# Splitting the per-head score maxima into high and low parts: work shared between VectorE and GpSimd for the later head pairs

A Trainium2 kernel in raw Bass, reviewed for correctness before it was run.

## The reference

~~~python
import numpy as np
import jax
import jax.numpy as jnp
def _softmax(x, axis=-1):
    return jax.nn.softmax(x, axis=axis)
def _gelu(x):
    return jax.nn.gelu(x, approximate=True)
def _silu(x):
    return jax.nn.silu(x)
def _sigmoid(x):
    return jax.nn.sigmoid(x)
def _layernorm(x, axis=-1, eps=1e-05):
    m = jnp.mean(x, axis=axis, keepdims=True)
    v = jnp.var(x, axis=axis, keepdims=True)
    return (x - m) / jnp.sqrt(v + eps)
def _scatter_add(tgt, idx, src, axis=0):
    return tgt.at[idx].add(src)
def _segment_sum(src, seg, n):
    return jax.ops.segment_sum(src, seg, n)
kernel_name = 'mk_recurrent_d1_jaxref_r4_ee35cf'
def setup_inputs(seed: int=0):
    np.random.seed(seed)
    _w = jnp.asarray
    def _L0_attn_setup():
        import jax, jax.numpy as jnp
        import numpy as np
        N_HEADS = 16
        ROPE_BASE = 10000.0
        def _rope(x):
            B, L, H, Dh = x.shape
            half = Dh // 2
            inv_freq = 1.0 / ROPE_BASE ** (jnp.arange(0, half, dtype=jnp.float32) / half)
            ang = jnp.arange(L, dtype=jnp.float32)[:, None] * inv_freq[None, :]
            cos = jnp.concatenate([jnp.cos(ang), jnp.cos(ang)], axis=-1).astype(x.dtype)
            sin = jnp.concatenate([jnp.sin(ang), jnp.sin(ang)], axis=-1).astype(x.dtype)
            cos = cos[None, :, None, :]
            sin = sin[None, :, None, :]
            x1, x2 = (x[..., :half], x[..., half:])
            rot = jnp.concatenate([-x2, x1], axis=-1)
            return x * cos + rot * sin
        key = jax.random.key(seed)
        k1, k2, k3 = jax.random.split(key, 3)
        B, L, D = (2, 512, 256)
        x = jax.random.normal(k1, (B, L, D), dtype=jnp.float32)
        w_qkv = jax.random.normal(k2, (3 * D, D), dtype=jnp.float32) * D ** (-0.5)
        w_out = jax.random.normal(k3, (D, D), dtype=jnp.float32) * D ** (-0.5)
        return {'x': x, 'w_qkv': w_qkv, 'w_out': w_out}
    _L0_attn_in = _L0_attn_setup()
    def _L0_ffn_setup():
        import jax, jax.numpy as jnp
        import numpy as np
        B, S, H, E, D = (4, 1024, 256, 8, 64)
        key = jax.random.key(seed)
        k0, k1, k2, k3, k4 = jax.random.split(key, 5)
        scale_h = 1.0 / np.sqrt(H)
        scale_d = 1.0 / np.sqrt(D)
        return {'x': jax.random.normal(k0, (B, S, H), dtype=jnp.float32), 'gate_w': jax.random.normal(k1, (E, H), dtype=jnp.float32) * scale_h, 'wg': jax.random.normal(k2, (E, H, D), dtype=jnp.float32) * scale_h, 'wu': jax.random.normal(k3, (E, H, D), dtype=jnp.float32) * scale_h, 'wd': jax.random.normal(k4, (E, D, H), dtype=jnp.float32) * scale_d}
    _L0_ffn_in = _L0_ffn_setup()
    _d = {'L0_attn_x': _L0_attn_in['x'], 'L0_attn_w_qkv': _L0_attn_in['w_qkv'], 'L0_attn_w_out': _L0_attn_in['w_out'], 'L0_ffn_gate_w': _L0_ffn_in['gate_w'], 'L0_ffn_wg': _L0_ffn_in['wg'], 'L0_ffn_wu': _L0_ffn_in['wu'], 'L0_ffn_wd': _L0_ffn_in['wd']}
    _x0 = _d['L0_attn_x']
    _d['L0_attn_x'] = jax.random.normal(jax.random.fold_in(jax.random.key(seed), 1), (2, 2048, 256), dtype=_x0.dtype)
    del _x0
    return _d
def reference(L0_attn_x, L0_attn_w_qkv, L0_attn_w_out, L0_ffn_gate_w, L0_ffn_wg, L0_ffn_wu, L0_ffn_wd):
    def _L0_attn_ref(x, w_qkv, w_out):
        import jax, jax.numpy as jnp
        import numpy as np
        N_HEADS = 16
        ROPE_BASE = 10000.0
        def _rope(x):
            B, L, H, Dh = x.shape
            half = Dh // 2
            inv_freq = 1.0 / ROPE_BASE ** (jnp.arange(0, half, dtype=jnp.float32) / half)
            ang = jnp.arange(L, dtype=jnp.float32)[:, None] * inv_freq[None, :]
            cos = jnp.concatenate([jnp.cos(ang), jnp.cos(ang)], axis=-1).astype(x.dtype)
            sin = jnp.concatenate([jnp.sin(ang), jnp.sin(ang)], axis=-1).astype(x.dtype)
            cos = cos[None, :, None, :]
            sin = sin[None, :, None, :]
            x1, x2 = (x[..., :half], x[..., half:])
            rot = jnp.concatenate([-x2, x1], axis=-1)
            return x * cos + rot * sin
        B, L, D = x.shape
        H = N_HEADS
        Dh = D // H
        qkv = jnp.einsum('bld,ed->ble', x, w_qkv)
        q, k, v = jnp.split(qkv, 3, axis=-1)
        q = q.reshape(B, L, H, Dh)
        k = k.reshape(B, L, H, Dh)
        v = v.reshape(B, L, H, Dh)
        q = _rope(q)
        k = _rope(k)
        scale = 1.0 / jnp.sqrt(jnp.asarray(Dh, dtype=x.dtype))
        scores = jnp.einsum('blhd,bmhd->bhlm', q, k) * scale
        attn = jax.nn.softmax(scores, axis=-1)
        out = jnp.einsum('bhlm,bmhd->blhd', attn, v).reshape(B, L, D)
        return jnp.einsum('bld,ed->ble', out, w_out)
    def _L0_ffn_ref(x, gate_w, wg, wu, wd):
        import jax, jax.numpy as jnp
        import numpy as np
        B, S, H, E, D = (4, 1024, 256, 8, 64)
        b, s, h = x.shape
        xf = x.reshape(-1, h)
        logits = jnp.einsum('th,eh->te', xf, gate_w)
        expert_idx = jnp.argmax(logits, axis=-1)
        onehot = jax.nn.one_hot(expert_idx, gate_w.shape[0], dtype=x.dtype)
        g = jnp.einsum('th,ehd->etd', xf, wg)
        u = jnp.einsum('th,ehd->etd', xf, wu)
        inter = jnp.square(jax.nn.relu(g)) * u
        inter = inter * onehot.T[:, :, None]
        out = jnp.einsum('etd,edh->th', inter, wd)
        return out.reshape(b, s, h)
    x = L0_attn_x
    xn = _layernorm(x, axis=-1)
    s = _L0_attn_ref(xn, L0_attn_w_qkv, L0_attn_w_out)
    g = _silu(_L0_ffn_ref(xn, L0_ffn_gate_w, L0_ffn_wg, L0_ffn_wu, L0_ffn_wd))
    x = x + s * g
    return x
_drawn_inputs = setup_inputs
def setup_inputs(seed=0):
    import zlib
    import numpy as np
    out = dict(_drawn_inputs(seed))
    spreads = {}
    factors = {}
    for name, (base, spread) in spreads.items():
        noise = np.random.default_rng([zlib.crc32(name.encode()), seed]).standard_normal(out[name].shape)
        drawn = base * np.exp(spread * noise) if base else spread * noise
        out[name] = jnp.asarray(drawn.astype(out[name].dtype))
    for name, factor in factors.items():
        out[name] = (out[name] * factor).astype(out[name].dtype)
    return out
~~~

## The kernel before

This version passed the check below.

Parts that the change does not touch are left out, as marked.

~~~python
import concourse.bass as bass
from concourse import mybir
from contextlib import ExitStack
def layer_kernel(nc, x_in, w_in, wout_in, wg_in, wu_in, wd_in, rope_in, ident_in, rank_in, out):
    F32, BF16, F32R = mybir.dt.float32, mybir.dt.bfloat16, mybir.dt.float32r
    ALU, ACT, AX = mybir.AluOpType, mybir.ActivationFunctionType, mybir.AxisListType
    B, L, D = 2, 2048, 256
    H, DH = 16, 16
    E, DE = 8, 64
    P = 128
    NT = B * L // P
    GT = 4
    NG = NT // GT
    W = GT * P
    KC = D // P
    KB = L // P
    XCUT = (0, GT, 2 * GT, 4 * GT, NT)
    LAG = 2
    HB = KB // 2
    UNITS = {t: ((t - HB - 6, 0),) for t in range(HB + 6, 2 * HB + 6)}
    late = [(q, 1) for q in range(HB)] + [(q, u) for q in range(HB, KB) for u in range(2)]
    UNITS.update({NT + LAG - 12 + i: tuple(late[2 * i:2 * i + 2]) for i in range(12)})
    NU = 2 * KB
    NF = NT + E - 1
    ZR = 3
    FG = 3
    TBS, EB, YB = (0, 5), 1, 6
    def y_bank(i):
        return YB + i % 2 if i < NF - 1 else TBS[0]
    XB = 4
    XR = 3
    SC = 11
    FB = 3
    FP = 8
    NE = -(-NF // FP) * FP
    NF2 = -(-NF // 2)
    QK = 2 * D
    VG = D + E
    NPART = 2
    KR = 3 * DH
    KS = KR + NPART
    ABASE = 64
    HM = 2 * KC
    NM = NPART * HM
    NH = B * H
    QT = L // W
    SCALE = DH ** -0.5
    EPS = 1e-5
    NC = B * KC
    NR = 4
    CP = NH // 2 // NC
    LOADS = 6
    CUTS = 4
    NBB = 3
    SPIN = 4
    WARM = 20
    PVB = 3
    AB = 4
    AHEAD = KB + 6
    GROUPS = ((0, 1), (1, 2), (2, 4))
    GROUP_OF = (0, 1, 2, 2)
    ROUND = 2 * 4
# ... lines 63 to 65 left out
    with ctx:
        def sb(name, shape, dt=F32):
            return ctx.enter_context(nc.sbuf_tensor(name, shape, dt))
        def sem(name):
            return ctx.enter_context(nc.semaphore(name))
        parts_d = nc.dram_tensor("parts_d", (NPART, 2, B * D, L), F32, kind="Internal").ap()
        onum_d = nc.dram_tensor("onum_d", (B * D, L), F32, kind="Internal").ap()
        orec_d = nc.dram_tensor("orec_d", (NH, L), F32, kind="Internal").ap()
        xs_d = nc.dram_tensor("xs_d", (NF * P, D), F32, kind="Internal").ap()
        ys_d = nc.dram_tensor("ys_d", (NF * P, D), F32, kind="Internal").ap()
# ... lines 76 to 90 left out
        ARENA = 18800
# ... lines 92 to 116 left out
        GROUPS_END = at[0]
# ... lines 118 to 120 left out
        HEADS_AT = at[0]
# ... lines 122 to 152 left out
        zeros_at = at[0]
        zeros = cut([ZR, D])
        after_zeros, at[0] = at[0], zeros_at
        hit = cut([NT, E])
        won = cut([NT, E])
        best_l = cut([NT])
        pos_f = cut([NT])
        expert_f = cut([NE])
        ends = [cut([2 * E]) for _ in range(2)]
        off = cut([E])
        assert at[0] <= after_zeros
        at[0] = after_zeros
        held = [cut([KB + NT, E]) for _ in range(2)]
        past_end = held[1].rearrange("p t e -> p (t e)")[:, 0:NE * (E - 1)].rearrange("p (i e) -> p i e", e=E - 1)
        own_b = cut([E], BF16)
        counts = cut([2 * E])
        tile_no = cut([NE])
        places = cut([FP])
        pos = cut([NT]).bitcast(mybir.dt.int32)
        expert = cut([NE // FP]).bitcast(mybir.dt.int32)
        packed_f = cut([NE // FP])
        ps = ctx.enter_context(nc.psum_tensor("ps", [P, 8, 512], F32))
        def bank_b(i):
            return ps[:, i, :].bitcast(BF16)
        x_loaded = [sem(f"x_loaded{i}") for i in range(len(XCUT) - 1)]
        ident_loaded = sem("ident_loaded")
        first_loaded = sem("first_loaded")
        weights_loaded = sem("weights_loaded")
        stats_done = sem("stats_done")
        dve_step = sem("dve_step")
        var_ready = sem("var_ready")
        std_ready = sem("std_ready")
        norm_ready = sem("norm_ready")
        xn_ready = sem("xn_ready")
        xt_done = sem("xt_done")
        xt_out = sem("xt_out")
        qkv_done = sem("qkv_done")
        qkv_out = sem("qkv_out")
        rotated = sem("rotated")
        rope_done = sem("rope_done")
        pt_done = sem("pt_done")
        hi_out = sem("hi_out")
        pt_out = sem("pt_out")
# ... lines 196 to 213 left out
        relu_done = sem("relu_done")
        hu_ready = sem("hu_ready")
        inter_ready = sem("inter_ready")
        inter_turned = sem("inter_turned")
        inter_out = sem("inter_out")
        down_staged = sem("down_staged")
        y_done = sem("y_done")
        y_out = sem("y_out")
        y_stored = [sem(f"y_stored{i}") for i in range(XR)]
        gate_ready = sem("gate_ready")
        first_ones = sem("first_ones")
        turn_ready = sem("turn_ready")
        table_set = sem("table_set")
        consts_ready = sem("consts_ready")
        a_loaded = [sem(f"a_loaded{i}") for i in range(2)]
        half_loaded = sem("half_loaded")
        e_scored = sem("e_scored")
        e_reduced = sem("e_reduced")
        a_scored = [sem(f"a_scored{i}") for i in range(len(GROUPS))]
        a_reduced = [sem(f"a_reduced{i}") for i in range(len(GROUPS))]
        mrow_ready = sem("mrow_ready")
        shift_loaded = [sem(f"shift_loaded{i}") for i in range(2)]
        loaded = [sem(f"loaded{i}") for i in range(2)]
        scored = [sem(f"scored{i}") for i in range(8)]
        exp_done = [sem(f"exp_done{i}") for i in range(8)]
        pv_done = [sem(f"pv_done{i}") for i in range(2)]
        v_staged = [sem(f"v_staged{i}") for i in range(2)]
        o_out = [sem(f"o_out{i}") for i in range(2)]
        o_stored = [sem(f"o_stored{i}") for i in range(2)]
        spread_in = [sem(f"spread_in{i}") for i in range(2)]
        rec_ready = [sem(f"rec_ready{i}") for i in range(2)]
        rec_stored = [sem(f"rec_stored{i}") for i in range(2)]
        chunk_loaded = sem("chunk_loaded")
        chunk_weighed = sem("chunk_weighed")
        last_weighed = sem("last_weighed")
        last_stored = sem("last_stored")
        x_back = sem("x_back")
        sums_spread = sem("sums_spread")
        sum_rows_ready = sem("sum_rows_ready")
        proj_done = sem("proj_done")
        res_ready = [sem(f"res_ready{i}") for i in range(NR)]
        res_stored = [sem(f"res_stored{i}") for i in range(NR)]
        PSTORES = 16 * NPART * 2
        NW = 2
        NP = NH // 2
        BENDS = (25, 89)
# ... lines 260 to 265 left out
        BANKS = banks_of_pair()
        assert BANKS[:NBB] == [BANKS[(n - NBB) % len(BANKS)] for n in range(NBB)]
        PAIR_BUSES = [BANKS.count(i) for i in range(NBB)]
        NB2 = KB // 2
        ENDT = KB // 2
        SETUP_STEPS = 7 * (len(XCUT) - 1)
        from_one = [*pv_done, *exp_done, *o_out, *o_stored, *a_reduced, *spread_in, *rec_stored]
        counters_set = sem("counters_set")
        def past(n):
            return n + 1
        def place_in_pair(s, kb, c):
            return (s * KB + kb) * QT + c
        LAST_BANKS = [(4, 5, 6, 7, 0, 1, 2)[n % 7] for n in range(KB * QT)]
# ... lines 279 to 291 left out
        block = ctx.enter_context(nc.Block())
        def stack_loads(eng, head, qstack, kstack, base, done, cols=slice(0, L)):
            rows = bass.ds(head * DH, DH)
            for i, (q_part, k_part) in enumerate(((0, 0), (0, 1), (1, 0))):
# ... lines 296 to 299 left out
        def _(sp):
# ... lines 301 to 307 left out
            for p in range(NT // 2):
# ... lines 309 to 330 left out
                if p == NT // 4 + 2:
                    stack_loads(sp, 1, qs[1], ks[1], 0, loaded[1])
            def load_a(head, s):
                stack_loads(sp, head, qs[s], ks[s], ABASE, a_loaded[s])
            def load(head, s):
                stack_loads(sp, head, qs[s], ks[s], 0, loaded[s])
            def shift(head, s):
                sp.wait_ge(mrow_ready, head + 1)
                for q in range(4):
                    sp.dma_start(qs[s][KR:KS, :].rearrange("a (t q i) -> a t q i", q=4, i=32)[:, :, q, :],
                                 mrow[32 * q:32 * (q + 1), :]).then_inc(shift_loaded[s], 16)
                    if isinstance(head, int) and head == NH - 1:
                        sp.dma_start(qs[s][ABASE + KR:ABASE + KS, :].rearrange("a (t q i) -> a t q i", q=4, i=32)[:, :, q, :],
                                     mrow[32 * q:32 * (q + 1), :]).then_inc(shift_loaded[s], 16)
            def store_sums(head, s, pi):
                sp.wait_ge(o_out[s], past(pi + 1))
                sp.wait_ge(rec_stored[s], past(pi * 16))
                sp.dma_start(spread[s], osb[s][0:P:32, :]).then_inc(spread_in[s], 16)
                for c in range(QT):
                    sp.dma_start(onum_d[bass.ds(head * DH, DH), c * W:(c + 1) * W],
                                 osb[s][32 * c + 1:32 * c + 1 + DH, :]).then_inc(o_stored[s], 16)
            def store_inverse(head, s, pi):
                sp.wait_ge(rec_ready[s], pi + 1 + s)
                sp.dma_start(orec_d[bass.ds(head, 1), :].rearrange("h (c t) -> (h c) t", t=L // P),
                             spread[s]).then_inc(rec_stored[s], 16)
            def store_last():
                sp.wait_ge(last_weighed, 1)
                for c in range(QT):
                    sp.dma_start(onum[P - DH:P, NC - 1, c * W:(c + 1) * W],
                                 osb[1][32 * c + 1:32 * c + 1 + DH, :]).then_inc(last_stored, 16)
            def load_head(head, s):
                rows, m = slice(P - 2 * DH, P - DH), NC - 1
                sp.wait_ge(o_stored[s], past(16 * QT * NP))
                sp.dma_start(onum[rows, m, :], onum_d[head * DH:(head + 1) * DH, :]).then_inc(chunk_loaded, 16)
                sp.wait_ge(rec_stored[s], past(16 * NP))
                src = orec_d[head:head + 1, :].unsqueeze(1).to_broadcast([1, DH, L])
                sp.dma_start(orec[rows, :], src).then_inc(chunk_loaded, 16)
            def load_chunk(m, p0, p1):
# ... lines 369 to 372 left out
                for s in range(2):
                    sp.wait_ge(o_stored[s], past(16 * QT * (m * CP + p1)))
                sp.dma_start(onum[rows, m, :], onum_d[m * P + rows.start:m * P + rows.stop, :]).then_inc(chunk_loaded, 16)
                for s in range(2):
                    sp.wait_ge(rec_stored[s], past(16 * (m * CP + p1)))
                src = orec_d[heads, :].unsqueeze(1).to_broadcast([(p1 - p0) * 2, DH, L])
                sp.dma_start(orec[rows, :], src).then_inc(chunk_loaded, 16)
# ... lines 380 to 411 left out
            def pair(pi, between=None):
                for s in range(2):
# ... lines 414 to 426 left out
                    if known and n == NH - 2:
                        for i in range(2):
                            sp.wait_ge(pv_done[i], past((NH - 1) * NB2))
                        sp.dma_start(x_sb[:, 0:KB, :], x_v[:, 0:KB, :]).then_inc(x_back, 16)
                    if not known or n + 2 < NH:
# ... lines 432 to 443 left out
            for m in range(NC):
# ... lines 445 to 447 left out
                if m == 0:
                    for i in range(XR):
                        sp.wait_ge(y_stored[i], 16 * len(range(i, NF // FG, XR)))
                if not peeled:
                    load_chunk(m, 0, CP)
# ... lines 453 to 459 left out
        def _(act):
# ... lines 461 to 469 left out
            def normal(t):
                if t % GT == 0:
                    act.wait_ge(norm_ready, max(k for k in range(len(XCUT) - 1) if XCUT[k] <= t) + 1)
                ins = nc.scalar.activation(gate[:, t, :], x_sb[:, t, :], ACT.Identity, bias=shift_x[:, t:t + 1],
                                           scale=rstd[:, t:t + 1])
# ... lines 475 to 525 left out
            def sums_out(s, pi):
                act.wait_ge(pv_done[1], past(pi * KB + (s + 1) * NB2))
                act.wait_ge(spread_in[s], past(pi * 16))
                act.wait_ge(o_stored[s], past(pi * (16 * QT)))
                nc.scalar.copy(osb[s], ps[:, PVB, :]).then_inc(o_out[s], 1)
            def turned_out(i):
# ... lines 532 to 535 left out
            def experts():
# ... lines 537 to 556 left out
                nc.scalar.activation(table_in[:, 1:2], table_in[:, 0:1], ACT.Exp)
            def exps(pi, s, first):
                for kb in range(KB):
                    slots = 2 if last_head(pi, s) and kb >= 2 else len(prob)
                    if not (isinstance(pi, int) and pi * 2 * KB + s * KB + kb < slots):
                        act.wait_ge(pv_done[kb % 2], past(pi * KB + (s * NB2 + kb // 2 + 1 - slots // 2)))
                    for c in range(QT):
                        bank = b_bank(pi, s, kb, c)
# ... lines 565 to 592 left out
        def _(dve):
            base, count = [0], [0]
            def link(ins, wait=True):
                count[0] += 1
                ins.then_inc(dve_step, 1)
                if wait:
                    dve.wait_ge(dve_step, base[0] + count[0])
            def statistics(lo, hi):
                for t in range(lo, hi):
                    nc.vector.bn_stats(stats[:, t, :], x_sb[:, t, :]).then_inc(stats_done, 1)
            def moments(k):
# ... lines 604 to 611 left out
                nc.vector.scalar_tensor_tensor(out=tmp[:, 2, ts], in0=tmp[:, 0, ts], scalar=0.25, in1=tmp[:, 1, ts],
                                               op0=ALU.mult, op1=ALU.add).then_inc(var_ready, 1)
            def inverse(k):
                ts = slice(XCUT[k], XCUT[k + 1])
# ... lines 616 to 647 left out
            def low_part(t):
# ... lines 649 to 651 left out
                nc.vector.tensor_tensor(pst[p % 2][:, HM:NM, here].bitcast(F32R),
                                        ps[:, 5, :].rearrange("p (m t) -> p m t", m=HM),
                                        pst[p % 2][:, 0:HM, here], ALU.subtract).then_inc(pt_out, 1)
            def reduce_early(n, t, u):
                dve.wait_ge(e_scored, n + 1)
                nc.vector.tensor_reduce(most_early[:, t, u:u + 1], ps[:, 6:8, :], AX.XY, ALU.max).then_inc(e_reduced, 1)
            early = [0]
            def early_maximum(slot, i):
# ... lines 660 to 687 left out
            def reduce(t, head_slot, tile, u):
                lo, hi = GROUPS[u]
                dve.wait_ge(a_scored[u], t + (1 - KB))
                if hi - lo == 1:
                    nc.vector.tensor_reduce(most[head_slot][:, tile, u:u + 1], ps[:, AB + lo, :], AX.X,
                                            ALU.max).then_inc(a_reduced[u], 1)
                else:
                    nc.vector.tensor_reduce(most[head_slot][:, tile, u:u + 1], ps[:, AB + lo:AB + hi, :], AX.XY,
                                            ALU.max).then_inc(a_reduced[u], 1)
            def cut_maxima(k, head, head_slot, slot_before=None, uses=None):
                if k == 0:
                    if isinstance(head, int) and head == 0:
                        dve.wait_ge(e_reduced, NU)
                    else:
                        for u in range(len(GROUPS)):
                            dve.wait_ge(a_reduced[u], past(head * KB))
                    parts = most_early if isinstance(head, int) and head == 0 else most[head_slot]
                    link(nc.vector.tensor_reduce(best_m, parts, AX.X, ALU.max), wait=False)
                else:
                    dve.wait_ge(dve_step, base[0] + count[0])
                if k == 1:
                    link(nc.vector.tensor_copy(mpart[:, 0:KB].bitcast(F32R), best_m), wait=False)
                elif k == 2:
                    link(nc.vector.tensor_tensor(mpart[:, KB:2 * KB].bitcast(F32R), best_m, mpart[:, 0:KB], ALU.subtract),
                         wait=False)
                elif k == 3:
                    if uses is not None:
                        dve.wait_ge(shift_loaded[slot_before], uses)
                    nc.vector.transpose(mrow, mpart).then_inc(mrow_ready, 1)
            routed = [0]
            def route(ins):
# ... lines 719 to 747 left out
            for t in range(KB, AHEAD):
                for u in range(len(GROUPS)):
                    reduce(t, t // KB, t % KB, u)
                if t == KB:
                    choose()
            assert count[0] == CUTS - 1
            def invert(s, n):
                dve.wait_ge(spread_in[s], past(n * 16))
                nc.vector.reciprocal(spread[s], spread[s]).then_inc(rec_ready[s], 1)
            def step(pi, last_pair, s, kb):
                g = pi * (2 * KB) + (s * KB + kb)
                ahead = kb + AHEAD - KB
                coming = not (last_pair and s == 1)
                if kb == 1 and isinstance(pi, int) and pi < FB and pi + s:
                    experts_of_tiles(pi * 2 + s - 1)
                if kb == 5:
                    invert(1 - s, pi + s)
                for u in range(len(GROUPS)):
                    if not last_pair or (s == 0 and ahead < KB):
                        reduce(g + AHEAD, (s + 1 + ahead // KB) % 2, ahead % KB, u)
                    k = 2 * (ahead - KB) + u // 2
                    if u != 1 and 0 <= k < CUTS and coming:
                        cut_maxima(k, pi * 2 + (s + 1), 1 - s, s, (pi + 1) * 64)
            def pair(pi, last_pair):
                for s in range(2):
                    for kb in range(KB):
                        step(pi, last_pair, s, kb)
            def experts():
                for j in range(NF2 + 1):
                    for i in (2 * j, 2 * j + 1):
                        if i >= NF:
                            continue
                        dve.wait_ge(relu_done, i + 1)
                        nc.vector.tensor_tensor(hu[i % 2], hr[i % 2], ps[:, EB + i % 2, DE:2 * DE], ALU.mult).then_inc(hu_ready, 1)
                        dve.wait_ge(hu_ready, i + 1)
                        if j >= 2:
                            dve.wait_ge(inter_turned, j - 1)
                        nc.vector.tensor_tensor(inter[j % 2][:, i % 2 * DE:(i % 2 + 1) * DE], hu[i % 2], hr[i % 2],
                                                ALU.mult).then_inc(inter_ready, 1)
                    if j >= 1:
                        dve.wait_ge(inter_turned, j)
                        if j >= 3:
                            dve.wait_ge(y_done, 2 * (j - 2))
                        nc.vector.tensor_copy(interT[(j - 1) % 2], ps[:, PVB, 0:P]).then_inc(inter_out, 1)
            for pi in range(FB):
                base[0], count[0] = pi * (2 * (CUTS - 1)) + (SETUP_STEPS + CUTS - 1), 0
                pair(pi, False)
                assert count[0] == 2 * (CUTS - 1)
            experts()
            with dve.Fori(FB, NP - 1) as pi:
                base[0], count[0] = pi * (2 * (CUTS - 1)) + (SETUP_STEPS + CUTS - 1), 0
                pair(pi, False)
                assert count[0] == 2 * (CUTS - 1)
            base[0], count[0] = (NP - 1) * (2 * (CUTS - 1)) + (SETUP_STEPS + CUTS - 1), 0
            pair(NP - 1, True)
            base[0], count[0] = base[0] + count[0], 0
            dve.wait_ge(sums_spread, 1)
            link(nc.vector.reciprocal(prob[1][:, 0:W], ps[:, AB, :]))
            dve.wait_ge(o_out[1], past(NP))
            nc.vector.tensor_tensor(osb[1], osb[1], prob[1][:, 0:W], ALU.mult).then_inc(last_weighed, 1)
            for b in range(B):
                for i in range(ENDT):
                    n = b * ENDT + i
                    if n == 0:
                        dve.wait_ge(gate_ready, 16 * NT)
                        dve.wait_ge(x_back, 16)
                    dve.wait_ge(proj_done, n + 1)
                    if n >= NR:
                        dve.wait_ge(res_stored[n % NR], 16 * (n // NR))
                    link(nc.vector.tensor_tensor(res[n % NR], ps[:, n % 4, :].rearrange("p (t d) -> p t d", d=D),
                                                 gate[:, 2 * n:2 * n + 2, :], ALU.mult))
                    nc.vector.tensor_tensor(res[n % NR], res[n % NR], x_sb[:, 2 * n:2 * n + 2, :],
                                            ALU.add).then_inc(res_ready[n % NR], 1)
        @block.gpsimd
        def _(pool):
            for counter in from_one:
                pool.sem_inc(counter, 1)
            pool.sem_inc(counters_set, 1)
            def step(ins):
                done[0] += 1
                ins.then_inc(pool_step, 1)
                pool.wait_ge(pool_step, done[0])
            done = [0]
            TT = nc.gpsimd.tensor_tensor
            nc.gpsimd.memset(zeros, 0.0).then_inc(pads_zeroed, 1)
            step(nc.gpsimd.memset(ones_b[:], 1.0))
            step(nc.gpsimd.affine_select(before_b[:], ones_b[:], [[1, P]], ALU.is_gt, 0.0, base=0, channel_multiplier=-1))
            nc.gpsimd.iota(tile_no, [[1, NE]], base=0, channel_multiplier=0, allow_small_or_imprecise_dtypes=True)
            for z in range(FP):
                nc.gpsimd.memset(places[:, z:z + 1], float(E ** z))
            for i in range(2):
                nc.gpsimd.memset(held[i][:, 0:KB, :], 0.0)
            for s in range(2):
                ins = nc.gpsimd.memset(vst[s], 1.0)
            ins.then_inc(consts_ready, 1)
            pool.wait_ge(consts_ready, 1)
            pool.wait_ge(weights_loaded, 16 * NW)
            hd = DH // 2
            for lo, src in ((0, 0), (hd, 0), (2 * hd, hd), (3 * hd, 2 * hd)):
                nc.gpsimd.tensor_copy(turn[:, :, lo:lo + hd], rope[:, :, src:src + hd]).then_inc(turn_ready, 1)
            pool.wait_ge(ident_loaded, 16)
            nc.gpsimd.tensor_copy(sum_rows[:].rearrange("p (c i) -> p c i", i=32),
                                  ident[:, 0:P:32].unsqueeze(2).to_broadcast([P, QT, 32])).then_inc(sum_rows_ready, 1)
            pool.wait_ge(turn_ready, 4)
            pool.wait_ge(sum_rows_ready, 1)
            for i in range(2):
                for lo in (32, ABASE + 32):
                    nc.gpsimd.memset(ks[i][lo:lo + 32, :], -1.0).then_inc(first_ones, 1)
            pool.wait_ge(first_ones, 4)
            def add_turned(t):
                pool.wait_ge(rotated, t + 1)
                if t >= 2:
# ... lines 860 to 862 left out
                for a in range(2):
                    TT(out[:, :, a, :], turned[:, :, 0, a, :], turned[:, :, 1, 1 - a, :], ALU.add).then_inc(rope_done, 1)
            for t in range(NT):
                add_turned(t)
            def route():
# ... lines 868 to 876 left out
                so_far = held[i]
                nc.gpsimd.tensor_copy(own_b, so_far[:, KB + NT - 1, :]).then_inc(own_ready, 1)
                return so_far
            def assign():
# ... lines 881 to 892 left out
                step(nc.gpsimd.tensor_scalar(off, off, float(P), -1.0, ALU.mult, ALU.add))
                TT(off, off, counts[:, 0:E], ALU.add).then_inc(off_ready, 1)
            def place(so_far):
                assign()
# ... lines 897 to 906 left out
            def scatter(lo, hi):
                for t in range(lo, hi):
                    if t:
                        pool.wait_ge(rows_sorted, 16 * t)
                    nc.gpsimd.indirect_dma_start(xs_d, bass.IndirectOffsetOnAxis(ap=pos[:, t:t + 1], axis=0),
                                                 gate[:, t, :], None).then_inc(rows_sorted, 16)
            def collect(lo, hi):
                if lo == 0:
                    for i in range(XR):
                        pool.wait_ge(y_stored[i], 16 * len(range(i, NF // FG, XR)))
                    pool.wait_ge(rows_sorted, 16 * NT)
                for t in range(lo, hi):
                    if t:
                        pool.wait_ge(gate_ready, 16 * t)
                    nc.gpsimd.indirect_dma_start(gate[:, t, :], None, ys_d,
                                                 bass.IndirectOffsetOnAxis(ap=pos[:, t:t + 1], axis=0)).then_inc(gate_ready, 16)
            def stage(b, j, s, pi):
                pool.wait_ge(o_out[s], past(pi))
                h = j * 2 + s
                pool.wait_ge(consts_ready, 1)
                nc.gpsimd.tensor_copy(vst[s][:, :, 1:1 + DH],
                                      v_sb[:, b * KB:(b + 1) * KB, bass.ds(h * DH, DH)]).then_inc(v_staged[s], 1)
            def stage_down():
                pool.wait_ge(expert_ready, 1)
                pool.wait_ge(expert_weights, 16 * 8)
                pool.wait_ge(v_staged[1], FB + 1)
                for i in range(1, NF, 2):
                    g, z = divmod(i, FP)
                    if z == 1:
                        packed = pool.value_load(expert[0:1, g:g + 1], min_val=0, max_val=E ** FP - 1)
                    which = pool.snap(packed // E ** z % E, min_val=0, max_val=E - 1)
                    if i >= 4:
                        pool.wait_ge(y_done, i - 3)
                    if i > 1:
                        pool.wait_ge(down_staged, i // 2)
                    nc.gpsimd.tensor_copy(down_up[i // 2 % 2][DE:P, :].unsqueeze(1),
                                          wd2[DE:P, bass.ds(which, 1), :]).then_inc(down_staged, 1)
            def weigh(m):
                pool.wait_ge(chunk_loaded, 16 * 2 * (m + 1))
                nc.gpsimd.tensor_tensor(onum[:, m, :], onum[:, m, :], orec, ALU.mult).then_inc(chunk_weighed, 1)
            for s in range(2):
                stage(0, 0, s, 0)
            so_far = route()
            place(so_far)
            scatter(0, SC)
            stage(0, 1, 0, 1)
            scatter(SC, 2 * SC)
            stage(0, 1, 1, 1)
            scatter(2 * SC, NT)
            pool.wait_ge(v_staged[1], 2)
            pool.wait_ge(pt_done, NT)
            pool.wait_ge(pt_out, NT)
            for pi in range(2, FB):
                for s in range(2):
                    stage(0, pi, s, pi)
            for s in range(2):
                stage(0, FB, s, FB)
            stage_down()
            collect(0, SC)
            stage(0, FB + 1, 0, FB + 1)
            collect(SC, 2 * SC)
            stage(0, FB + 1, 1, FB + 1)
            collect(2 * SC, NT)
            for m in range(1, NC):
                b, first = divmod(m * CP, H // 2)
                skip = max(0, FB + 2 - m * CP)
                with pool.Fori(first + skip, first + CP) as j:
                    for s in range(2):
                        stage(b, j, s, j + b * (H // 2))
                weigh(m - 1)
            pool.wait_ge(chunk_loaded, 16 * 2 * (NC + 1))
            nc.gpsimd.tensor_tensor(onum[0:P - DH, NC - 1, :], onum[0:P - DH, NC - 1, :], orec[0:P - DH, :],
                                    ALU.mult).then_inc(chunk_weighed, 1)
        @block.tensor
        def _(pe):
            pe.wait_ge(counters_set, 1)
            pe.wait_ge(ident_loaded, 16)
            for _ in range(WARM):
                nc.tensor.matmul(ps[:, 7, 0:P], ident[:], ident[:], start=True, stop=True)
            pe.wait_ge(first_loaded, 16)
            def turn_x(n, i):
                pe.wait_ge(xn_ready, n + 1)
                if n or i:
                    pe.wait_ge(xt_out, n * 2 + i)
                for j in range(2 * i, 2 * i + 2):
                    for k in range(KC):
                        last = nc.tensor.transpose(ps[:, 4, (2 * k + j % 2) * P:(2 * k + j % 2 + 1) * P],
                                                   gate[:, n * GT + j, k * P:(k + 1) * P], ident[:])
                last.then_inc(xt_done, 1)
            def qkv(t, k):
                n, j = divmod(t, GT)
                o = 2 * (t % 2)
# ... lines 999 to 1059 left out
            def score_a(t, head_slot, tile, c):
                u = GROUP_OF[c]
                if c == GROUPS[u][0]:
                    pe.wait_ge(a_reduced[u], past(t - KB))
                ins = nc.tensor.matmul(ps[:, AB + c, :], qs[head_slot][ABASE:ABASE + KR, tile * P:(tile + 1) * P].bitcast(F32R),
                                       ks[head_slot][ABASE:ABASE + KR, c * W:(c + 1) * W].bitcast(F32R), start=True, stop=True)
                if c == GROUPS[u][1] - 1:
                    ins.then_inc(a_scored[u], 1)
            def score(pi, s, kb, c):
                bank = b_bank(pi, s, kb, c)
                pe.wait_ge(exp_done[bank], past(b_before(pi, s, kb, c)))
                if last_head(pi, s) and kb * QT + c < QT:
                    pe.wait_ge(a_reduced[GROUP_OF[c]], past(NH * KB - KB))
                at = ABASE if last_head(pi, s) and c % 2 else 0
                nc.tensor.matmul(ps[:, bank, :], ks[s][at:at + KS, kb * P:(kb + 1) * P].bitcast(F32R),
                                 qs[s][at:at + KS, c * W:(c + 1) * W].bitcast(F32R), start=True, stop=True).then_inc(scored[bank], 1)
            def weigh_values(n, lo, hi):
                pi, in_pair = divmod(n, 2 * KB)
                s, kb = divmod(in_pair, KB)
                if kb == 0 and lo == 0:
                    pe.wait_ge(v_staged[s], pi + 1)
                    pe.wait_ge(o_out[1 - s], past(pi + s))
                if lo == 0:
                    for c in range(1, QT):
                        pe.wait_ge(exp_done[b_bank(pi, s, kb, c)], past(b_before(pi, s, kb, c) + 1))
                for c in range(QT):
                    last = nc.tensor.matmul(ps[32 * c:32 * (c + 1), PVB, lo:hi], vst[s][:, kb, :],
                                            prob_of(pi, s, kb)[:, c * W + lo:c * W + hi],
                                            start=(kb == 0 and lo == 0), stop=(kb == KB - 1 and hi == W))
                if hi == W:
                    last.then_inc(pv_done[kb % 2], 1)
            def weigh_behind(p, first):
                place, step = p % ROUND, first + (p - first * QT) // ROUND * 2 - 2
                if p < first * QT + ROUND:
# ... lines 1094 to 1104 left out
            for t in range(KB, AHEAD):
                if t == AHEAD - 1:
                    pe.wait_ge(loaded[0], 16 * LOADS)
                    pe.wait_ge(shift_loaded[0], 64)
                    for c in range(QT - 1):
                        score(0, 0, 0, c)
# ... lines 1111 to 1122 left out
            def pair(pi, last_pair, hold=False):
                for s in range(2):
                    for kb in range(KB):
# ... lines 1126 to 1134 left out
                        if with_b and kb == KB - 1:
                            pe.wait_ge(loaded[b_slot], (pi + 1 + s) * (16 * LOADS))
                            pe.wait_ge(shift_loaded[b_slot], (pi + 1 + s) * 64 + 64 * last_head(b_pi, b_slot))
                        first = FB * 2 * KB if pi >= FB else 0
                        if hold and s == 1 and 2 <= kb <= 1 + NE // FP:
# ... lines 1140 to 1177 left out
            def open_experts():
                for c in range(QT):
                    pe.wait_ge(exp_done[b_bank(FB - 1, 1, KB - 1, c)], past(b_before(FB - 1, 1, KB - 1, c) + 1))
                turn_sorted(0)
            def open_heads():
                pe.wait_ge(loaded[0], (FB + 1) * (16 * LOADS))
                pe.wait_ge(shift_loaded[0], (FB + 1) * 64)
                pe.wait_ge(xs_out, NF)
                pe.wait_ge(hu_ready, NF)
# ... lines 1187 to 1189 left out
            def experts():
                pe.wait_ge(a_reduced[GROUP_OF[TBS[1] - AB]], past(FB * 2 * KB + AHEAD - KB))
                turn_sorted(1)
                pe.wait_ge(expert_weights, 16 * 8)
                for j in range(NF2 + 2):
# ... lines 1195 to 1208 left out
                    if 1 <= j <= NF2:
                        if j == 1:
                            pe.wait_ge(o_out[1], past(FB))
                        pe.wait_ge(inter_ready, min(2 * j, NF))
                        if j >= 2:
# ... lines 1214 to 1217 left out
                    if j >= 2:
                        if j == 2:
                            pe.wait_ge(a_reduced[GROUP_OF[YB - AB]], past(FB * 2 * KB + AHEAD - KB))
                        elif j <= NF2:
                            pe.wait_ge(y_out, 2 * (j - 2))
# ... lines 1223 to 1246 left out
            for b in range(B):
                for i in range(ENDT):
# ... lines 1249 to 1255 left out
                    if n == 1:
                        pe.wait_ge(o_out[1], past(NP))
                        pe.wait_ge(sum_rows_ready, 1)
                        pe.wait_ge(exp_done[AB], past(LAST_BANKS.count(AB)))
# ... lines 1260 to 1270 left out
def kernel(L0_attn_x, L0_attn_w_qkv, L0_attn_w_out, L0_ffn_gate_w, L0_ffn_wg, L0_ffn_wu, L0_ffn_wd):
# ... lines 1272 to 1283 left out
    arrays = {
# ... lines 1285 to 1290 left out
        "rope": np.tile(rows(table), (1, x.shape[0], 1)),
        "ident": np.eye(128, dtype=np.float32),
        "rank": np.tile(np.arange(e, 0, -1, dtype=np.float32), (128, 1)),
# ... lines 1294 to 1296 left out
    for name, a in arrays.items():
        feed[f"in_{name}"] = a
        args.append(nc.dram_tensor(f"in_{name}", a.shape, mybir.dt.from_np(a.dtype), kind="ExternalInput").ap())
    args.append(nc.dram_tensor("out", x.shape, mybir.dt.float32, kind="ExternalOutput").ap())
# ... lines 1301 to 1304 left out
~~~

## The change

From pair `FB` on, VectorE should only reduce the per-tile maxima into `best_m` and transpose the finished `mpart`. The rounding into a high part and the remainder move to GpSimd, so VectorE no longer spends its time or its `dve_step` waits on them. Three new semaphores, `best_ready`, `high_ready` and `low_ready`, hand `best_m` and `mpart` back and forth once per head. GpSimd's program is unrolled up to pair 7, so that the gather of expert outputs is spread in eight equal pieces between the cuts and the value staging.

~~~diff
--- before.py
+++ after.py
@@ -170,8 +170,9 @@
         places = cut([FP])
         pos = cut([NT]).bitcast(mybir.dt.int32)
         expert = cut([NE // FP]).bitcast(mybir.dt.int32)
         packed_f = cut([NE // FP])
+        nothing = cut([KB])
         ps = ctx.enter_context(nc.psum_tensor("ps", [P, 8, 512], F32))
         def bank_b(i):
             return ps[:, i, :].bitcast(BF16)
         x_loaded = [sem(f"x_loaded{i}") for i in range(len(XCUT) - 1)]
@@ -231,8 +232,11 @@
         e_reduced = sem("e_reduced")
         a_scored = [sem(f"a_scored{i}") for i in range(len(GROUPS))]
         a_reduced = [sem(f"a_reduced{i}") for i in range(len(GROUPS))]
         mrow_ready = sem("mrow_ready")
+        best_ready = sem("best_ready")
+        high_ready = sem("high_ready")
+        low_ready = sem("low_ready")
         shift_loaded = [sem(f"shift_loaded{i}") for i in range(2)]
         loaded = [sem(f"loaded{i}") for i in range(2)]
         scored = [sem(f"scored{i}") for i in range(8)]
         exp_done = [sem(f"exp_done{i}") for i in range(8)]
@@ -765,10 +769,20 @@
                 for u in range(len(GROUPS)):
                     if not last_pair or (s == 0 and ahead < KB):
                         reduce(g + AHEAD, (s + 1 + ahead // KB) % 2, ahead % KB, u)
                     k = 2 * (ahead - KB) + u // 2
-                    if u != 1 and 0 <= k < CUTS and coming:
-                        cut_maxima(k, pi * 2 + (s + 1), 1 - s, s, (pi + 1) * 64)
+                    if u != 1 and coming:
+                        if isinstance(pi, int) and pi < FB:
+                            if 0 <= k < CUTS:
+                                cut_maxima(k, pi * 2 + (s + 1), 1 - s, s, (pi + 1) * 64)
+                        elif k == 0:
+                            for v in range(len(GROUPS)):
+                                dve.wait_ge(a_reduced[v], past((pi * 2 + (s + 1)) * KB))
+                            nc.vector.tensor_reduce(best_m, most[1 - s], AX.X, ALU.max).then_inc(best_ready, 1)
+                        elif k == 2:
+                            dve.wait_ge(low_ready, pi * 2 + (s + 1 - 2 * FB))
+                            dve.wait_ge(shift_loaded[s], (pi + 1) * 64)
+                            nc.vector.transpose(mrow, mpart).then_inc(mrow_ready, 1)
             def pair(pi, last_pair):
                 for s in range(2):
                     for kb in range(KB):
                         step(pi, last_pair, s, kb)
@@ -793,14 +807,13 @@
                 base[0], count[0] = pi * (2 * (CUTS - 1)) + (SETUP_STEPS + CUTS - 1), 0
                 pair(pi, False)
                 assert count[0] == 2 * (CUTS - 1)
             experts()
+            base[0], count[0] = FB * (2 * (CUTS - 1)) + (SETUP_STEPS + CUTS - 1), 0
             with dve.Fori(FB, NP - 1) as pi:
-                base[0], count[0] = pi * (2 * (CUTS - 1)) + (SETUP_STEPS + CUTS - 1), 0
                 pair(pi, False)
-                assert count[0] == 2 * (CUTS - 1)
-            base[0], count[0] = (NP - 1) * (2 * (CUTS - 1)) + (SETUP_STEPS + CUTS - 1), 0
             pair(NP - 1, True)
+            assert count[0] == 0
             base[0], count[0] = base[0] + count[0], 0
             dve.wait_ge(sums_spread, 1)
             link(nc.vector.reciprocal(prob[1][:, 0:W], ps[:, AB, :]))
             dve.wait_ge(o_out[1], past(NP))
@@ -834,8 +847,9 @@
             step(nc.gpsimd.affine_select(before_b[:], ones_b[:], [[1, P]], ALU.is_gt, 0.0, base=0, channel_multiplier=-1))
             nc.gpsimd.iota(tile_no, [[1, NE]], base=0, channel_multiplier=0, allow_small_or_imprecise_dtypes=True)
             for z in range(FP):
                 nc.gpsimd.memset(places[:, z:z + 1], float(E ** z))
+            nc.gpsimd.memset(nothing, 0.0)
             for i in range(2):
                 nc.gpsimd.memset(held[i][:, 0:KB, :], 0.0)
             for s in range(2):
                 ins = nc.gpsimd.memset(vst[s], 1.0)
@@ -943,8 +957,15 @@
                                           wd2[DE:P, bass.ds(which, 1), :]).then_inc(down_staged, 1)
             def weigh(m):
                 pool.wait_ge(chunk_loaded, 16 * 2 * (m + 1))
                 nc.gpsimd.tensor_tensor(onum[:, m, :], onum[:, m, :], orec, ALU.mult).then_inc(chunk_weighed, 1)
+            def cut_maxima(head):
+                n = head - 2 * FB
+                pool.wait_ge(best_ready, n)
+                pool.wait_ge(mrow_ready, head)
+                TT(mpart[:, 0:KB].bitcast(F32R), best_m, nothing, ALU.add).then_inc(high_ready, 1)
+                pool.wait_ge(high_ready, n)
+                TT(mpart[:, KB:2 * KB].bitcast(F32R), best_m, mpart[:, 0:KB], ALU.subtract).then_inc(low_ready, 1)
             for s in range(2):
                 stage(0, 0, s, 0)
             so_far = route()
             place(so_far)
@@ -961,20 +982,23 @@
                     stage(0, pi, s, pi)
             for s in range(2):
                 stage(0, FB, s, FB)
             stage_down()
-            collect(0, SC)
-            stage(0, FB + 1, 0, FB + 1)
-            collect(SC, 2 * SC)
-            stage(0, FB + 1, 1, FB + 1)
-            collect(2 * SC, NT)
-            for m in range(1, NC):
+            for j in range(FB, 2 * CP - 1):
+                for s in range(2):
+                    n = 2 * (j - FB) + s
+                    collect(NT * n // (2 * (2 * CP - 1 - FB)), NT * (n + 1) // (2 * (2 * CP - 1 - FB)))
+                    cut_maxima(2 * j + s + 1)
+                    stage(0, j + 1, s, j + 1)
+            weigh(0)
+            for m in range(2, NC):
                 b, first = divmod(m * CP, H // 2)
-                skip = max(0, FB + 2 - m * CP)
-                with pool.Fori(first + skip, first + CP) as j:
+                with pool.Fori(first, first + CP) as j:
                     for s in range(2):
+                        cut_maxima((j + b * (H // 2)) * 2 + (s - 1))
                         stage(b, j, s, j + b * (H // 2))
                 weigh(m - 1)
+            cut_maxima(2 * NP - 1)
             pool.wait_ge(chunk_loaded, 16 * 2 * (NC + 1))
             nc.gpsimd.tensor_tensor(onum[0:P - DH, NC - 1, :], onum[0:P - DH, NC - 1, :], orec[0:P - DH, :],
                                     ALU.mult).then_inc(chunk_weighed, 1)
         @block.tensor
~~~

## The check

The check is the build for the chip, then a run in the instruction-level simulator with its race detector on. The run must end, and the outputs must be finite and agree with the reference within bounds. The ways it can end:

A. it passes
B. a data race: two accesses to the same memory (SBUF, PSUM or DRAM) that nothing orders, a PSUM bank conflict among them
C. a semaphore race: a wait that different increments can meet, or an increment or clear that is not ordered with a wait and can change what the wait sees
D. deadlock or hang: instructions wait on each other for ever, whether the build finds the cycle, the simulator stops, or the run times out
E. NaN or inf turns up in an output or on the way
F. wrong values: finite, but they differ from the reference by more than the check allows
G. a read of memory that was never written or still holds another tile's data, or an access out of bounds
H. the build refuses the kernel: no space, an operand or instruction that the hardware rules do not allow, or a check of the builder such as low-precision accumulation
I. the chip stops the program with an error

## The review, before the run

**Head coverage.** With `FB`=3 and `NP`=16, VectorE takes the new branch for heads 2·pi+s+1 with pi=3..15. `coming` drops the last, so these are heads 7..31, 25 in all.
- GpSimd's unrolled part, j=3..6, calls `cut_maxima(2 * j + s + 1)`: heads 7..14.
- Its loops over pairs 8..15 call `(j + b * 8) * 2 + (s - 1)`: heads 15..30.
- The trailing `cut_maxima(2 * NP - 1)` is head 31.

None is missed or doubled, and heads 0..6 keep the old path. `k` is 0 at kb=10 and 2 at kb=11, both with u=0, so each branch fires once per head.

**Counts.** After head h, `best_ready` and `low_ready` stand at h−6. GpSimd waits for `n = head - 2 * FB`. VectorE waits for `pi * 2 + (s + 1 - 2 * FB)`, which is 1 at pi=3, s=0. Each semaphore has one incrementing engine, and the next increment comes only after the wait on the previous one.

**best_m.** VectorE writes it and GpSimd reads it after `best_ready`. The next write follows VectorE's wait on `low_ready`, which the second GpSimd read increments. At the handover, head 6's readers finish before its k==3 transpose.

**mpart.** GpSimd overwrites it only after `pool.wait_ge(mrow_ready, head)`, meaning head−1 has been transposed. The low part waits for `high_ready`, and the transpose waits for `low_ready`.

**mrow and most.** The `shift_loaded[s]` wait of (pi+1)·64 is the old one. The next write into `most[1 - s]` is a head later, behind the same handshake.

**dve_step.** Three early pairs add 6 each, so the fixed base `FB * 6 + SETUP_STEPS + 3` is exact. Later pairs call no `link`, as `assert count[0] == 0` confirms. The final reciprocal therefore waits for the true count.

**Deadlock.** GpSimd's order is cut(h), stage(h+1), cut(h+1). Stage(h) needs the `o_out` of head h−2. TensorE waits for that same `o_out` before weighing head h−1, well before VectorE reaches kb=10 there. Head h−1's values were staged before cut(h−1).
- Cut(7) now stands behind `collect(0, 4)` and all of `y_stored`. VectorE and TensorE run the experts before pair 3. SP's y stores lie in omitted lines, but they must run during the experts to free three buffers.
- `weigh(0)` precedes cut(15) and needs chunk 0, which covers pairs 0..3. `weigh(1)` precedes cut(23) and needs pairs up to 7. Several heads of slack remain.
- Cut(31) precedes the final `chunk_loaded` wait, so the last chunks cannot close a cycle.

**Collect.** The bounds are 32·n//8, so 4 columns of `pos` per step and 32 in total. The `y_stored` and `rows_sorted` waits run at lo=0. `gate` is next read on VectorE after `gate_ready` reaches 16·32.

**Staging.** Pairs 4..7 are unrolled, and 8..15 come from m=2 and 3. The `v_staged` order is unchanged.

**nothing.** Its memset precedes the `vst` memsets, whose last one increments `consts_ready`, and GpSimd waits on that. `places` and `held` rely on the same pattern.

**Numerics.** The high part is written through an F32R view, as VectorE did, and the remainder is the exact difference. A small rounding error in the shift would be common to every key of a query and cancel in the softmax. Both GpSimd operands are SBUF, so there is no PSUM access.

**Least trust.** `nothing = cut([KB])` adds 16 words to the hand-sized `ARENA = 18800`, and the allocation lines are not all shown. A full arena would stop the build. `nothing` also lives until head 31, longer than neighbours such as `pos`. It would be overwritten if a later buffer shares that space. It is the last visible cut, and `pos` already lives beside the chunk 0 load, so overlap looks unlikely. GpSimd writing F32R is the other unproved spot, but VectorE issues the same operation with that output type.

A 79%, B 5%, C 2%, D 4%, E 1%, F 2%, G 1%, H 6%, I 0%

Forecast: A.

## The result

The version passed the check. It also gave the right result on a Trainium2 chip.

## An earlier try

An earlier version of this change deadlocked:

~~~text
DeadlockException: Deadlock detected!
simulate(): machine quiescent with 37 timeline(s) still parked — deadlock:
  core 0 I-11208: parked on DeviceAcquire { device: Engine { engine: PE, component: WAIT_STAGE }, role: OTHER, parts: DeviceParts { mask: 65535, mode: 0 } }
  core 0 I-11208: parked on SemWait { wait: SyncWait { sync_type: semaphore, id: 168, ant_name: Some("a_reduced1"), wait_mode: sem_ge_imm, wait_value: Some(115), wait_reg: None }, receive_overhead_ns: 29 }
  core 0 I-11209: parked on DeviceAcquire { device: Engine { engine: PE, component: WAIT_STAGE }, role: OTHER, parts: DeviceParts { mask: 65535, mode: 0 } }
  core 0 I-11210: parked on DeviceAcquire { device: Engine { engine: PE, component: WAIT_STAGE }, role: OTHER, parts: DeviceParts { mask: 65535, mode: 0 } }
  core 0 I-11211: parked on DeviceAcquire { device: Engine { engine: PE, component: WAIT_STAGE }, role: OTHER, parts: DeviceParts { mask: 65535, mode: 0 } }
  core 0 I-11212: parked on DeviceAcquire { device: Engine { engine: PE, component: WAIT_STAGE }, role: OTHER, parts: DeviceParts { mask: 65535, mode: 0 } }
[cut]
~~~

From that version to this one:

~~~diff
--- before.py
+++ after.py
@@ -952,48 +952,58 @@
                     if i >= 4:
                         pool.wait_ge(y_done, i - 3)
                     if i > 1:
                         pool.wait_ge(down_staged, i // 2)
                     nc.gpsimd.tensor_copy(down_up[i // 2 % 2][DE:P, :].unsqueeze(1),
                                           wd2[DE:P, bass.ds(which, 1), :]).then_inc(down_staged, 1)
             def weigh(m):
                 pool.wait_ge(chunk_loaded, 16 * 2 * (m + 1))
                 nc.gpsimd.tensor_tensor(onum[:, m, :], onum[:, m, :], orec, ALU.mult).then_inc(chunk_weighed, 1)
+            def cut_maxima(head):
+                n = head - 2 * FB
+                pool.wait_ge(best_ready, n)
+                pool.wait_ge(mrow_ready, head)
+                TT(mpart[:, 0:KB].bitcast(F32R), best_m, nothing, ALU.add).then_inc(high_ready, 1)
+                pool.wait_ge(high_ready, n)
+                TT(mpart[:, KB:2 * KB].bitcast(F32R), best_m, mpart[:, 0:KB], ALU.subtract).then_inc(low_ready, 1)
             for s in range(2):
                 stage(0, 0, s, 0)
             so_far = route()
             place(so_far)
             scatter(0, SC)
             stage(0, 1, 0, 1)
             scatter(SC, 2 * SC)
             stage(0, 1, 1, 1)
             scatter(2 * SC, NT)
             pool.wait_ge(v_staged[1], 2)
             pool.wait_ge(pt_done, NT)
             pool.wait_ge(pt_out, NT)
             for pi in range(2, FB):
                 for s in range(2):
                     stage(0, pi, s, pi)
             for s in range(2):
                 stage(0, FB, s, FB)
             stage_down()
-            collect(0, SC)
-            stage(0, FB + 1, 0, FB + 1)
-            collect(SC, 2 * SC)
-            stage(0, FB + 1, 1, FB + 1)
-            collect(2 * SC, NT)
-            for m in range(1, NC):
+            for j in range(FB, 2 * CP - 1):
+                for s in range(2):
+                    n = 2 * (j - FB) + s
+                    collect(NT * n // (2 * (2 * CP - 1 - FB)), NT * (n + 1) // (2 * (2 * CP - 1 - FB)))
+                    cut_maxima(2 * j + s + 1)
+                    stage(0, j + 1, s, j + 1)
+            weigh(0)
+            for m in range(2, NC):
                 b, first = divmod(m * CP, H // 2)
-                skip = max(0, FB + 2 - m * CP)
-                with pool.Fori(first + skip, first + CP) as j:
+                with pool.Fori(first, first + CP) as j:
                     for s in range(2):
+                        cut_maxima((j + b * (H // 2)) * 2 + (s - 1))
                         stage(b, j, s, j + b * (H // 2))
                 weigh(m - 1)
+            cut_maxima(2 * NP - 1)
             pool.wait_ge(chunk_loaded, 16 * 2 * (NC + 1))
             nc.gpsimd.tensor_tensor(onum[0:P - DH, NC - 1, :], onum[0:P - DH, NC - 1, :], orec[0:P - DH, :],
                                     ALU.mult).then_inc(chunk_weighed, 1)
         @block.tensor
         def _(pe):
             pe.wait_ge(counters_set, 1)
             pe.wait_ge(ident_loaded, 16)
             for _ in range(WARM):
                 nc.tensor.matmul(ps[:, 7, 0:P], ident[:], ident[:], start=True, stop=True)
~~~

## Which parts matter

Each of these was run through the same check:

- the change without its part at lines 769 to 770 (from `if u != 1 and 0 <= k < CUTS and coming:`) of the kernel before: was refused by the build ("AssertionError:  /   line 1315, in kernel: layer_kernel(nc, *args) /   line 596, in layer_kernel: @block.vector")
- the change without its part at lines 947 to 977 (from `for s in range(2):`) of the kernel before: deadlocked ("DeadlockException: Deadlock detected! / simulate(): machine quiescent with 37 timeline(s) still parked — deadlock: /   core 0 I-11208: parked on DeviceAcquire { device: Engine { engine: PE, component: WAIT_STAGE }, role: OTHER, parts: DeviceParts { mask: 65535, mode: 0 } }")

## Why

**Why no cycle closes over `low_ready`.** The early try and the run without the lines 947 to 977 part are the same case: VectorE has its new branch, but no GpSimd `cut_maxima` exists. Only that function increments `low_ready`. VectorE's first wait on it comes at k == 2, and k = 2·(kb − 10) + u // 2, so that is pi=3, s=0, kb=11, u=0. There g = 107, and `reduce` handles tile 129.

In VectorE's code order the u=0 reduce of tile 129 comes first, then the `low_ready` wait, then the u=1 reduce. The u=1 reductions done are therefore tiles 16 to 128, which is 113. `a_reduced[1]` starts at one, so it stands at 114.

The lines that call `score_a` for these tiles are left out; taking c in rising order, c=0 of tile 130 comes first on TensorE. It needs `a_reduced[0]` at 115, which has been reached. Then c=1 executes `pe.wait_ge(a_reduced[u], past(t - KB))`, which is again 115. That is the parked wait `a_reduced1 ... wait_value: Some(115)`. So TensorE waits for VectorE, and VectorE waits for an increment that does not exist. VectorE's own entry is not in the printed dump; its place is inferred from the count.

The full change supplies the missing increments. GpSimd cuts heads 7 to 14 in the unrolled part, 15 to 30 in its loops and 31 at the end, 25 in all. VectorE asks for 12 pairs twice and the last pair once, also 25. The first wait value, `pi * 2 + (s + 1 - 2 * FB)`, is 1, and so is `n = head - 2 * FB` for head 7. One more in either formula would make the first wait unmeetable (not run).

**Order on GpSimd.** Between cut(h) and cut(h+1) stands the staging of head h+1, which needs the output of head h−1. TensorE already waits for that output before it weighs head h, so that staging adds no later demand.

`cut_maxima(2 * NP - 1)` comes before the wait for `16 * 2 * (NC + 1)`. The load of head 30 waits for `rec_stored`, whose reciprocal VectorE issues at kb=5 of the last half pair. That is after its wait for head 31's cut. With those two GpSimd lines swapped, the kernel should hang (not run; the SP loop is partly left out).

**`best_m` and `mpart`.**
- `best_ready` orders VectorE's write of `best_m` before both GpSimd reads.
- `low_ready` orders those reads before VectorE's next write.
- `pool.wait_ge(mrow_ready, head)` keeps `mpart` until head − 1 has been transposed.
- `high_ready` orders the high part before the subtraction.
- Without the `low_ready` wait, VectorE could transpose a half-written `mpart` (not run).

**`dve_step`.** After three early pairs the counter is 3·6 + 28 + 3 = 49, which equals the new base. The old base, 15·6 + 31 = 121, would make the final reciprocal wait for 122 while the counter reaches 50 there: a hang (not run).

The run without the lines 769 to 770 part was refused with an `AssertionError` in the vector block. With the old branch, `count[0]` would be 6 from the loop body, traced once, plus 3 from the last pair. That fails `assert count[0] == 0`. The trace does not print which assertion failed, but the other printed ones see unchanged counts.

**Not settled.** Cut(7) now waits behind all of `y_stored`, and `weigh(0)`, `weigh(1)` and `weigh(2)` stand before cuts 15, 23 and 31. The passing run shows that these waits are met. Much of SP's program is left out, so its order cannot be counted here. No run isolates `nothing` or the `mrow_ready` wait.

## On a chip

The kernel also gave the right result on a Trainium2 chip, which covers the GpSimd F32R writes and the handshake for that run. What stays open is the speed: the Trainium skill's SBUF page says that VectorE and GpSimd share a port pair, though on trn2 `tensor_reduce` does not contend for it; no timing is shown, so whether the moved work delays either engine is not known.

## The review in hindsight

The forecast was right. The deciding steps were the head count, 7 to 31 with none missed, and the match of the wait values: "`pi * 2 + (s + 1 - 2 * FB)`, which is 1 at pi=3, s=0." The early try confirms that this handshake carries the result, since without the GpSimd half the kernel deadlocks, and the parked TensorE wait puts VectorE, by inference, at that wait.

The `dve_step` arithmetic was also right, and the run refused at build fits the new assertion, though the trace does not name it.

Two small flaws remain. The deadlock list names `weigh(0)` and `weigh(1)` but leaves out `weigh(2)`, which stands before cut(31) and needs pairs 8 to 11. The visible loop `for m in range(2, NC)` with `weigh(m - 1)` shows it; counted in heads, it has the same slack.

The remark that "VectorE issues the same operation with that output type" holds for the subtraction only. The high part was a `tensor_copy` on VectorE and is an add of `nothing` on GpSimd. Neither flaw touches the forecast.

## What to carry to other kernels

When a step of a chain moves to another engine, count the new semaphore's increments and waits over every peeled part, loop and tail, and check the first and last values. Then read the new engine's whole program order for waits that stand in front of each hand-over, because the engine that waits now inherits them. If a running counter loses some of its increments, recompute every later base; an assertion on the traced count can turn a mismatch into a build error.
